# A change to a kernel

A Trainium2 kernel in Tile for eight cores. Each change is traced through the code before it is run; then its result is given, and at the end why.

## The inputs

From the reference program:

~~~python
kernel_name = 'mk_xattn_ffn_d1_seqx_r2_a49de9'
~~~

The reference program's inputs, by name, type and shape, before any split over the cores:

~~~text
x: bfloat16 [2, 2048, 512]
ctx_768: bfloat16 [2, 77, 384]
L0_xattn_Wq: bfloat16 [512, 512]
L0_xattn_Wk: bfloat16 [384, 512]
L0_xattn_Wv: bfloat16 [384, 512]
L0_xattn_Wo: bfloat16 [512, 512]
L0_xattn_bo: bfloat16 [512]
L0_ffn_gate_w: bfloat16 [8, 512]
L0_ffn_w1: bfloat16 [8, 512, 2048]
L0_ffn_w2: bfloat16 [8, 2048, 512]
~~~

## The kernel

This version passes the check below. Lines that stand in the diff are not repeated here, as marked.

~~~python
import numpy as np
import ml_dtypes
import concourse.bass as bass
from concourse import mybir
DT = mybir.dt
BF = DT.bfloat16
F32 = DT.float32
I32 = DT.int32
U32 = DT.uint32
ACT = mybir.ActivationFunctionType
OP = mybir.AluOpType
AX = mybir.AxisListType
ALL8 = ("core_a", "core_b", "hbm")
G = [list(range(8))]
NB, T, D, H, DH, NE, F, NK, CK = 2, 2048, 512, 8, 64, 8, 2048, 77, 384
K = 512
EPS = 1e-5
BIG = 4096.0
STEPS = [2.0**19, 2.0**14, 2.0**9, 2.0**4, 1.0]
def input_shard_spec():
    return {
        "x": (None, ALL8, None),
        "L0_ffn_w1": (ALL8, None, None),
        "L0_ffn_w2": (ALL8, None, None),
# ... lines 25 to 31 stand in the diff
    sel = np.zeros((128, H, NK))
    for h in range(H):
        sel[h, h, :] = -1.0
# ... lines 35 to 46 stand in the diff
        rows.append(np.arange(32) * s)
# ... lines 48 to 69 stand in the diff
        ctx_t = cst.tile([NK, NB, CK], BF, name="ctx_t")
        wq = cst.tile([128, 4, D], BF, name="wq")
        wkk = cst.tile([128, 3, D], BF, name="wkk")
        wv = cst.tile([128, 3, D], BF, name="wv")
        wo = cst.tile([128, 4, D], BF, name="wo")
        bo = cst.tile([128, D], BF, name="bo")
        gw = cst.tile([NE, D], BF, name="gw")
# ... lines 77 to 225 stand in the diff
            with tc.collective(replica_groups=G, shared_outs=[V[b][:]], sems=1) as cc:
                inc = cc.remote_dma_broadcast_einops(V[b][:], probs[b][:], remote_sem=cc.sems[0], rearrange="R p S t -> S p R t")
                cc.wait_inc(cc.sems[0], inc, acquire=[V[b][:]])
            agv = agd[b][:, :].rearrange("(r t p) d -> p r t d", p=128, t=2)
            with tc.collective(replica_groups=G, shared_outs=[agv], sems=1) as cc:
                inc = cc.remote_dma_broadcast_einops(agv, xl2[b][:], remote_sem=cc.sems[0], repeat="R p t d -> S p R t d")
                cc.wait_inc(cc.sems[0], inc, acquire=[agv])
        idx, gate = {}, {}
        def topk(b):
# ... lines 235 to 383 stand in the diff
        for b in range(NB):
            nc.sync.dma_start(
# ... lines 386 to 398 stand in the diff
~~~

## The check

Each version is built for the chip and then run in the instruction-level simulator with its race detector on. The run must end, and the outputs must be finite and agree with the reference within bounds. A version can fail by a data race, a semaphore race, a deadlock, NaN or inf, wrong values, a read of memory that it has not written, or a refusal by the build. The simulator fills memory that was never written with NaN and refuses most reads of bytes that still belong to an earlier tile. Tile gives a tile its slot at its first write; tiles of one tag take their slots in the order in which the code first writes them, while other ready work may be reordered; a deadlock over slots is found when the kernel is built.

## Change 1, to the kernel above

~~~diff
--- before.py
+++ after.py
@@ -25,7 +25,6 @@
     }
 def _const_bf():
     p = np.arange(128)
-    ident = np.eye(128)
     tri = (p[:, None] < p[None, :]).astype(np.float64)
     ones = np.ones((128, 128))
     iota = np.tile(p[None, :].astype(np.float64), (128, 1))
@@ -35,12 +34,10 @@
     vals = np.zeros((128, 16, 2))
     vals[:, :, 0] = np.arange(16)[None, :]
     vals[:, :, 1] = p[:, None]
-    oz = np.zeros((128, 2, 128))
-    oz[:, 0, :64] = 1.0
-    oz[:, 1, 64:] = 1.0
-    parts = [ident, tri, ones, iota, sel.reshape(128, -1), vals.reshape(128, -1), oz.reshape(128, -1)]
+    parts = [tri, ones, iota, vals.reshape(128, -1)]
     offs = np.cumsum([0] + [q.shape[1] for q in parts])
-    return np.concatenate(parts, 1).astype(ml_dtypes.bfloat16), [int(o) for o in offs]
+    bf = ml_dtypes.bfloat16
+    return np.eye(128).astype(bf), sel[:8].reshape(8, -1).astype(bf), np.concatenate(parts, 1).astype(bf), [int(o) for o in offs]
 def _const_f32():
     rows = []
     for r, s in enumerate(STEPS):
@@ -48,22 +45,34 @@
     for r, s in enumerate(STEPS):
         rows.append(np.full(32, s))
     return np.tile(np.concatenate(rows)[None, :], (128, 1)).astype(np.float32)
+def drain(g, n=10**6):
+    for _ in range(n):
+        if next(g, StopIteration) is StopIteration:
+            return False
+    return True
 def kernel(tc, ins, outs):
     nc = tc.nc
     x, ctx, out = ins["x"], ins["ctx_768"], outs[0]
-    cb_np, co = _const_bf()
+    id_np, sel_np, cb_np, co = _const_bf()
     cf_np = _const_f32()
+    id_d = nc.inline_tensor(id_np, name="idbf")
+    sel_d = nc.inline_tensor(sel_np, name="selbf")
     cb_d = nc.inline_tensor(cb_np, name="cbf")
     cf_d = nc.inline_tensor(cf_np, name="cf32")
     agd = [nc.dram_tensor(f"agd{b}", [T, D], BF) for b in range(NB)]
     dns = [nc.dram_tensor(f"dns{b}", [T, D], BF) for b in range(NB)]
+    ET = mybir.EngineType
     with (
         tc.sbuf_pool(name="cst", bufs=1) as cst,
         tc.sbuf_pool(name="wk", bufs=2) as wk,
         tc.psum_pool(name="pb", bufs=4) as pb,
         tc.psum_pool(name="pt", bufs=2) as pt,
         tc.psum_pool(name="ps", bufs=2) as ps,
+        tc.manual_schedule(engines={ET.PE, ET.DVE, ET.Activation, ET.Pool, ET.SP}),
     ):
+        V_, A_, P_, G_ = nc.vector, nc.scalar, nc.tensor, nc.gpsimd
+        identt = cst.tile([128, 128], BF, name="identt")
+        selt = cst.tile([8, H * NK], BF, name="selt")
         cb = cst.tile([128, cb_np.shape[1]], BF, name="cb")
         cf = cst.tile([128, cf_np.shape[1]], F32, name="cf")
         xt = cst.tile([128, NB, 2, D], BF, name="xt")
@@ -77,149 +86,193 @@
         w1 = cst.tile([128, 4, F], BF, name="w1")
         w2 = cst.tile([128, 16, D], BF, name="w2")
         zt = cst.tile([128, 2048], BF, name="zt")
+        warm = cst.tile([128, 512], BF, name="warm")
         nc.sync.dma_start(out=xt[:, 0], in_=x[0].rearrange("(t p) d -> p t d", p=128))
-        nc.scalar.dma_start(out=cb[:], in_=cb_d[:, :])
-        nc.sync.dma_start(out=ctx_t[:], in_=ctx[:, :, :].rearrange("b j c -> j b c"))
-        nc.scalar.dma_start(out=wkk[:], in_=ins["L0_xattn_Wk"][:, :].rearrange("(t p) f -> p t f", p=128))
+        nc.scalar.dma_start(out=identt[:], in_=id_d[:, :])
         nc.sync.dma_start(out=wq[:], in_=ins["L0_xattn_Wq"][:, :].rearrange("(t p) f -> p t f", p=128))
-        nc.scalar.dma_start(out=wv[:], in_=ins["L0_xattn_Wv"][:, :].rearrange("(t p) f -> p t f", p=128))
+        nc.scalar.dma_start(out=ctx_t[:], in_=ctx[:, :, :].rearrange("b j c -> j b c"))
+        nc.sync.dma_start(out=wkk[:], in_=ins["L0_xattn_Wk"][:, :].rearrange("(t p) f -> p t f", p=128))
+        nc.scalar.dma_start(out=selt[:], in_=sel_d[:, :])
+        nc.sync.dma_start(out=wv[:], in_=ins["L0_xattn_Wv"][:, :].rearrange("(t p) f -> p t f", p=128))
         nc.sync.dma_start(out=wo[:], in_=ins["L0_xattn_Wo"][:, :].rearrange("(t p) f -> p t f", p=128))
+        nc.sync.dma_start(out=bo[:], in_=ins["L0_xattn_bo"][:].unsqueeze(0).to_broadcast([128, D]))
+        nc.sync.dma_start(out=xt[:, 1], in_=x[1].rearrange("(t p) d -> p t d", p=128))
         nc.sync.dma_start(out=gw[:], in_=ins["L0_ffn_gate_w"][:, :])
-        nc.sync.dma_start(out=bo[:], in_=ins["L0_xattn_bo"][:].unsqueeze(0).to_broadcast([128, D]))
-        nc.scalar.dma_start(out=xt[:, 1], in_=x[1].rearrange("(t p) d -> p t d", p=128))
-        nc.scalar.dma_start(out=cf[:], in_=cf_d[:, :])
+        nc.sync.dma_start(out=cb[:], in_=cb_d[:, :])
+        nc.sync.dma_start(out=cf[:], in_=cf_d[:, :])
         for q in range(4):
             nc.sync.dma_start(out=w1[:, q], in_=ins["L0_ffn_w1"][0, q * 128 : (q + 1) * 128, :])
-        nc.gpsimd.memset(zt[:], 0.0)
-        ident = cb[:, co[0] : co[1]]
-        tri = cb[:, co[1] : co[2]]
-        ones = cb[:, co[2] : co[3]]
-        iota = cb[:, co[3] : co[4]]
-        sel = cb[:, co[4] : co[5]].rearrange("p (h j) -> p h j", h=H)
-        vals = cb[:, co[5] : co[6]].rearrange("p (c v) -> p c v", v=2)
-        oz = cb[:, co[6] : co[7]].rearrange("p (a m) -> p a m", a=2)
+        ident = identt[:]
+        tri = cb[:, co[0] : co[1]]
+        ones = cb[:, co[1] : co[2]]
+        iota = cb[:, co[2] : co[3]]
+        vals = cb[:, co[3] : co[4]].rearrange("p (c v) -> p c v", v=2)
+        sel = selt[:].rearrange("p (h j) -> p h j", h=H)
         iot = [cf[:, r * 32 : (r + 1) * 32] for r in range(5)]
+        V_.memset(warm[:], 0.0)
+        mhalf = cst.tile([128, 2], F32, name="mhalf")
+        kbd = cst.tile([128, NB, 4, 2 * NK], BF, name="kbd")
+        v1 = cst.tile([NK, NB, H, DH + 1], BF, name="v1")
+        G_.memset(mhalf[:], -0.5)
+        G_.memset(kbd[:], 0.0)
+        G_.memset(v1[:, :, :, DH : DH + 1], 1.0)
+        def warmup(n):
+            pw = pb.tile([128, 512], F32, name="pw", tag="big")
+            for _ in range(n):
+                P_.matmul(pw[:], lhsT=warm[:, 0:128], rhs=warm[:], start=True, stop=True)
         ctxT = cst.tile([128, 3, NB, NK], BF, name="ctxT")
-        for b in range(NB):
-            p_t = pt.tile([128, 3, 128], BF, name="p_t", tag="tr")
-            for t in range(3):
-                nc.tensor.transpose(p_t[:, t, :NK], ctx_t[:, b, t * 128 : (t + 1) * 128], ident[:NK, :NK])
-            nc.vector.tensor_copy(ctxT[:, :, b], p_t[:, :, :NK])
-        kbd = cst.tile([128, NB, 4, 2 * NK], BF, name="kbd")
-        vz = cst.tile([NK, NB, 4, 2, 128], BF, name="vz")
-        nc.gpsimd.memset(kbd[:], 0.0)
-        nc.gpsimd.memset(vz[:], 0.0)
-        for i in range(4):
-            pk = ps.tile([128, NB, NK], F32, name="pk", tag="s")
-            for t in range(3):
-                nc.tensor.matmul(
-                    pk[:].rearrange("p b j -> p (b j)"),
-                    lhsT=wkk[:, t, i * 128 : (i + 1) * 128],
-                    rhs=ctxT[:, t].rearrange("p b j -> p (b j)"),
-                    start=t == 0,
-                    stop=t == 2,
-                )
-            nc.vector.tensor_copy(kbd[0:64, :, i, 0:NK], pk[0:64])
-            nc.scalar.copy(kbd[64:128, :, i, NK : 2 * NK], pk[64:128])
-        for b in range(NB):
+        def ctx_transposes():
+            for b in range(NB):
+                p_t = pt.tile([128, 3, 128], BF, name="p_t", tag="tr")
+                for t in range(3):
+                    P_.transpose(p_t[:, t, :NK], ctx_t[:, b, t * 128 : (t + 1) * 128], ident[:NK, :NK])
+                A_.copy(ctxT[:, :, b], p_t[:, :, :NK])
+        def k_proj():
+            for i in range(4):
+                pk = ps.tile([128, NB, NK], F32, name="pk", tag="s")
+                for t in range(3):
+                    P_.matmul(
+                        pk[:].rearrange("p b j -> p (b j)"),
+                        lhsT=wkk[:, t, i * 128 : (i + 1) * 128],
+                        rhs=ctxT[:, t].rearrange("p b j -> p (b j)"),
+                        start=t == 0,
+                        stop=t == 2,
+                    )
+                V_.tensor_copy(kbd[0:64, :, i, 0:NK], pk[0:64])
+                A_.copy(kbd[64:128, :, i, NK : 2 * NK], pk[64:128])
+        def v_proj(b):
             pv = pb.tile([NK, D], F32, name="pv", tag="big")
             for t in range(3):
-                nc.tensor.matmul(pv[:], lhsT=ctxT[:, t, b], rhs=wv[:, t], start=t == 0, stop=t == 2)
-            pvv = pv[:].rearrange("p (i a d) -> p i a d", i=4, a=2)
-            nc.vector.tensor_copy(vz[:, b, :, 0, 0:64], pvv[:, :, 0])
-            nc.scalar.copy(vz[:, b, :, 1, 64:128], pvv[:, :, 1])
+                P_.matmul(pv[:], lhsT=ctxT[:, t, b], rhs=wv[:, t], start=t == 0, stop=t == 2)
+            A_.copy(v1[:, b, :, 0:DH], pv[:].rearrange("p (h d) -> p h d", h=H))
         gwT = cst.tile([128, 4, NE], BF, name="gwT")
-        pg = pt.tile([128, 4, NE], BF, name="pg", tag="tr")
-        for t in range(4):
-            nc.tensor.transpose(pg[:, t], gw[:, t * 128 : (t + 1) * 128], ident[:NE, :NE])
-        nc.vector.tensor_copy(gwT[:], pg[:])
+        def gw_transposes():
+            pg = pt.tile([128, 4, NE], BF, name="pg", tag="tr")
+            for t in range(4):
+                P_.transpose(pg[:, t], gw[:, t * 128 : (t + 1) * 128], ident[:NE, :NE])
+            A_.copy(gwT[:], pg[:])
         x1 = cst.tile([128, NB, 2, D], F32, name="x1")
-        def layernorm(dst, src):
-            st = wk.tile([128, 6], F32, name="st")
-            mv = wk.tile([128, 2], F32, name="mv")
-            rs = wk.tile([128, 1], F32, name="rs")
-            nc.vector.bn_stats(st[:], src)
-            nc.vector.bn_aggr(mv[:], st[:])
-            nc.vector.tensor_scalar(rs[:], mv[:, 1:2], EPS, None, op0=OP.add)
-            nc.gpsimd.tensor_tensor(rs[:], rs[:], mhalf[:], op=OP.pow)
-            nc.vector.tensor_scalar(dst, src, mv[:, 0:1], rs[:], op0=OP.subtract, op1=OP.mult)
-        mhalf = cst.tile([128, 1], F32, name="mhalf")
-        nc.gpsimd.memset(mhalf[:], -0.5)
-        def transpose_to(dst, src):
+        def add_bias(b):
+            for t in range(2):
+                G_.tensor_tensor(x1[:, b, t], xt[:, b, t], bo[:], op=OP.add)
+        def ln_stats(mv, rs, src):
+            st = wk.tile([128, 6], F32, name="st", bufs=4)
+            V_.bn_stats(st[:], src)
+            V_.bn_aggr(mv, st[:])
+            V_.tensor_scalar(rs, mv[:, 1:2], EPS, None, op0=OP.add)
+        def transpose_to(dst, src, cp):
             p_t = pt.tile([128, 4, 128], BF, name="p_t4", tag="tr")
             for t in range(4):
-                nc.tensor.transpose(p_t[:, t], src[:, t * 128 : (t + 1) * 128], ident)
-            nc.any.tensor_copy(dst, p_t[:])
-        probs = {}
-        xl2 = {}
+                P_.transpose(p_t[:, t], src[:, t * 128 : (t + 1) * 128], ident)
+            cp(dst, p_t[:])
+        vcp, acp = V_.tensor_copy, A_.copy
+        probs, xl2 = {}, {}
         def attention(b):
+            mv = wk.tile([128, 2, 2], F32, name="mv")
+            rs = wk.tile([128, 2], F32, name="rs")
+            for t in range(2):
+                ln_stats(mv[:, t], rs[:, t : t + 1], xt[:, b, t])
+            G_.tensor_tensor(rs[:], rs[:], mhalf[:], op=OP.pow)
+            yield "stats"
             xlT = wk.tile([128, 4, 256], BF, name="xlT")
             for t in range(2):
                 xl = wk.tile([128, D], BF, name="xl")
-                layernorm(xl[:], xt[:, b, t])
-                transpose_to(xlT[:, :, t * 128 : (t + 1) * 128], xl[:])
-                nc.gpsimd.tensor_tensor(x1[:, b, t], xt[:, b, t], bo[:], op=OP.add)
+                V_.tensor_scalar(xl[:], xt[:, b, t], mv[:, t, 0:1], rs[:, t : t + 1], op0=OP.subtract, op1=OP.mult)
+                transpose_to(xlT[:, :, t * 128 : (t + 1) * 128], xl[:], acp if t == 0 or b == 1 else vcp)
+            yield "xlT"
             qT = wk.tile([128, 4, 256], BF, name="qT")
             for i in range(4):
                 pq = pb.tile([128, 256], F32, name="pq", tag="big")
                 for t in range(4):
-                    nc.tensor.matmul(pq[:], lhsT=wq[:, t, i * 128 : (i + 1) * 128], rhs=xlT[:, t], start=t == 0, stop=t == 3)
-                nc.any.tensor_copy(qT[:, i], pq[:])
-            mT = wk.tile([128, 256], BF, name="mT")
-            for t in range(2):
-                mx = wk.tile([128, 128], BF, name="mx")
-                nc.gpsimd.memset(mx[:], 0.0)
+                    P_.matmul(pq[:], lhsT=wq[:, t, i * 128 : (i + 1) * 128], rhs=xlT[:, t], start=t == 0, stop=t == 3)
+                (acp if i % 2 == 0 or b == 1 else vcp)(qT[:, i], pq[:])
+            yield "q"
+            mT = wk.tile([8, 256], BF, name="mT")
+            p_m = pt.tile([8, 256], BF, name="p_m", tag="tr")
+            mx = wk.tile([128, 2, 8], BF, name="mx")
+            for t in range(2):
                 for hf in range(2):
                     psm = pb.tile([128, 4, NK], F32, name="psm", tag="big")
                     for i in range(2):
-                        nc.tensor.matmul(
+                        P_.matmul(
                             psm[:, 2 * i : 2 * i + 2].rearrange("p a j -> p (a j)"),
                             lhsT=qT[:, 2 * hf + i, t * 128 : (t + 1) * 128],
                             rhs=kbd[:, b, 2 * hf + i],
                             start=True,
                             stop=True,
                         )
-                    nc.vector.tensor_reduce(mx[:, 4 * hf : 4 * hf + 4], psm[:], axis=AX.X, op=OP.max)
-                p_m = pt.tile([128, 128], BF, name="p_m", tag="tr")
-                nc.tensor.transpose(p_m[:], mx[:], ident)
-                nc.any.tensor_copy(mT[:, t * 128 : (t + 1) * 128], p_m[:])
-            aT = wk.tile([128, 4, 256], BF, name="aT")
+                    V_.tensor_reduce(mx[:, t, 4 * hf : 4 * hf + 4], psm[:], axis=AX.X, op=OP.max)
+                yield f"max{t}"
+            for t in range(2):
+                P_.transpose(p_m[:, t * 128 : (t + 1) * 128], mx[:, t], ident)
+            acp(mT[:], p_m[:])
+            yield "mT"
+            eT = []
             for i in range(4):
                 pe_ = pb.tile([NK, 2, 256], F32, name="pe_", tag="big")
                 for a in range(2):
-                    nc.tensor.matmul(pe_[:, a], lhsT=kbd[:, b, i, a * NK : (a + 1) * NK], rhs=qT[:, i], start=True, stop=False)
-                    nc.tensor.matmul(pe_[:, a], lhsT=sel[:, 2 * i + a], rhs=mT[:], start=False, stop=True)
-                eT = wk.tile([NK, 2, 256], BF, name="eT")
-                nc.scalar.activation(eT[:], pe_[:], ACT.Exp, scale=DH**-0.5)
-                pa = pb.tile([128, 2, 256], F32, name="pa", tag="big")
-                for a in range(2):
-                    nc.tensor.matmul(pa[:, 0], lhsT=vz[:, b, i, a], rhs=eT[:, a], start=a == 0, stop=a == 1)
-                for a in range(2):
-                    nc.tensor.matmul(pa[:, 1], lhsT=oz[:NK, a], rhs=eT[:, a], start=a == 0, stop=a == 1)
-                rc = wk.tile([128, 256], F32, name="rc")
-                nc.vector.reciprocal(rc[:], pa[:, 1])
-                nc.vector.tensor_tensor(aT[:, i], pa[:, 0], rc[:], op=OP.mult)
-            pp = wk.tile([128, NE, 2], F32, name="pp")
+                    P_.matmul(pe_[:, a], lhsT=kbd[:, b, i, a * NK : (a + 1) * NK], rhs=qT[:, i], start=True, stop=False)
+                    P_.matmul(pe_[:, a], lhsT=sel[:, 2 * i + a], rhs=mT[:], start=False, stop=True)
+                e = wk.tile([NK, 2, 256], BF, name="eT", bufs=4)
+                A_.activation(e[:], pe_[:], ACT.Exp, scale=DH**-0.5)
+                eT.append(e)
+            yield "exp"
+            at = wk.tile([128, 2, H, DH], BF, name="at")
+            for hf in range(2):
+                for t in range(2):
+                    po = pb.tile([128, 4, DH + 1], F32, name="pav", tag="big")
+                    for h in range(4):
+                        hh = 4 * hf + h
+                        P_.matmul(po[:, h], lhsT=eT[hh // 2][:, hh % 2, t * 128 : (t + 1) * 128], rhs=v1[:, b, hh], start=True, stop=True)
+                    rc = wk.tile([128, 4], F32, name="rc", bufs=4)
+                    V_.reciprocal(rc[:], po[:, :, DH])
+                    V_.tensor_tensor(
+                        at[:, t, 4 * hf : 4 * hf + 4],
+                        po[:, :, 0:DH],
+                        rc[:].unsqueeze(2).to_broadcast([128, 4, DH]),
+                        op=OP.mult,
+                    )
+                    yield f"av{hf}{t}"
+            aT = wk.tile([128, 4, 256], BF, name="aT")
+            for t in range(2):
+                transpose_to(aT[:, :, t * 128 : (t + 1) * 128], at[:, t].rearrange("p h d -> p (h d)"), acp)
+                yield f"aT{t}"
             xl2[b] = wk.tile([128, 2, D], BF, name="xl2")
+            mv = wk.tile([128, 2, 2], F32, name="mv2")
+            rs = wk.tile([128, 2], F32, name="rs2")
+            pys = []
             for t in range(2):
                 py = pb.tile([128, D], F32, name="py", tag="big")
                 for i in range(4):
-                    nc.tensor.matmul(py[:], lhsT=aT[:, i, t * 128 : (t + 1) * 128], rhs=wo[:, i], start=i == 0, stop=i == 3)
-                nc.vector.tensor_tensor(x1[:, b, t], py[:], x1[:, b, t], op=OP.add)
-                layernorm(xl2[b][:, t], x1[:, b, t])
+                    P_.matmul(py[:], lhsT=aT[:, i, t * 128 : (t + 1) * 128], rhs=wo[:, i], start=i == 0, stop=i == 3)
+                pys.append(py)
+            for t in range(2):
+                V_.tensor_tensor(x1[:, b, t], pys[t][:], x1[:, b, t], op=OP.add)
+                yield f"x1{t}"
+                ln_stats(mv[:, t], rs[:, t : t + 1], x1[:, b, t])
+                G_.tensor_tensor(rs[:, t : t + 1], rs[:, t : t + 1], mhalf[:, 0:1], op=OP.pow)
+                yield f"ln2{t}"
+            psc = ps.tile([128, 2, NE], F32, name="psc", tag="s")
+            for t in range(2):
+                V_.tensor_scalar(xl2[b][:, t], x1[:, b, t], mv[:, t, 0:1], rs[:, t : t + 1], op0=OP.subtract, op1=OP.mult)
                 x2T = wk.tile([128, 4, 128], BF, name="x2T")
-                transpose_to(x2T[:], xl2[b][:, t])
-                psc = ps.tile([128, NE], F32, name="psc", tag="s")
+                transpose_to(x2T[:], xl2[b][:, t], acp)
                 for i in range(4):
-                    nc.tensor.matmul(psc[:], lhsT=x2T[:, i], rhs=gwT[:, i], start=i == 0, stop=i == 3)
-                m8 = wk.tile([128, 1], F32, name="m8")
-                s8 = wk.tile([128, 1], F32, name="s8")
-                e8 = wk.tile([128, NE], F32, name="e8")
-                nc.vector.tensor_reduce(m8[:], psc[:], axis=AX.X, op=OP.max, negate=True)
-                nc.scalar.activation(e8[:], psc[:], ACT.Exp, bias=m8[:], accum_out=s8[:])
-                nc.vector.reciprocal(s8[:], s8[:])
-                nc.vector.tensor_scalar(pp[:, :, t], e8[:], s8[:], None, op0=OP.mult)
+                    P_.matmul(psc[:, t], lhsT=x2T[:, i], rhs=gwT[:, i], start=i == 0, stop=i == 3)
+                yield f"x2T{t}"
+            m8 = wk.tile([128, 2], F32, name="m8")
+            s8 = wk.tile([128, 2], F32, name="s8")
+            e8 = wk.tile([128, 2, NE], F32, name="e8")
+            V_.tensor_reduce(m8[:], psc[:], axis=AX.X, op=OP.max, negate=True)
+            for t in range(2):
+                A_.activation(e8[:, t], psc[:, t], ACT.Exp, bias=m8[:, t : t + 1], accum_out=s8[:, t : t + 1])
+            V_.reciprocal(s8[:], s8[:])
+            pp = wk.tile([128, NE, 2], F32, name="pp")
+            V_.tensor_tensor(
+                pp[:].rearrange("p e t -> p t e"), e8[:], s8[:].unsqueeze(2).to_broadcast([128, 2, NE]), op=OP.mult
+            )
             probs[b] = pp
+            yield "probs"
         V = {}
         def exchange(b):
             V[b] = cst.tile([128, 8, 2], F32, name=f"V{b}")
@@ -235,149 +288,224 @@
             v = V[b][:].rearrange("p r t -> p (r t)")
             ki = wk.tile([128, 16], I32, name="ki")
             kf = wk.tile([128, 16], F32, name="kf")
-            nc.vector.tensor_scalar(ki[:], v.bitcast(I32), 6, None, op0=OP.logical_shift_right)
-            nc.vector.tensor_copy(kf[:], ki[:])
             ws = wk.tile([128, 6, 32], F32, name="ws")
-            nc.vector.tensor_copy(ws[:, 0:5], cf[:, 160:320].rearrange("p (r c) -> p r c", r=5))
-            nc.vector.memset(ws[:, 0, 0:1], 0.0)
-            kb = kf[:].unsqueeze(2).to_broadcast([128, 16, 32])
+            V_.tensor_copy(ws[:, 0:5], cf[:, 160:320].rearrange("p (r c) -> p r c", r=5))
+            V_.memset(ws[:, 0, 0:1], 0.0)
+            V_.tensor_scalar(ki[:], v.bitcast(I32), 6, None, op0=OP.logical_shift_right)
+            V_.tensor_copy(kf[:], ki[:])
+            df = {}
+            for r in range(1, 5):
+                nt = 16 if r == 4 else 32
+                df[r] = wk.tile([128, 16, 32], F32, name=f"df{r}", bufs=1)
+                G_.tensor_tensor(
+                    df[r][:, :, :nt],
+                    kf[:].unsqueeze(2).to_broadcast([128, 16, nt]),
+                    iot[r][:, :nt].unsqueeze(1).to_broadcast([128, 16, nt]),
+                    op=OP.subtract,
+                )
+            vv = wk.tile([128, 16, 4], BF, name="vv")
             for r in range(5):
                 nt = 16 if r == 4 else 32
                 cmp = wk.tile([128, 16, 32], BF, name="cmp")
-                nc.vector.scalar_tensor_tensor(
-                    cmp[:, :, :nt],
-                    iot[r][:, :nt].unsqueeze(1).to_broadcast([128, 16, nt]),
-                    ws[:, r, 0:1],
-                    kf[:].unsqueeze(2).to_broadcast([128, 16, nt]),
-                    op0=OP.add,
-                    op1=OP.is_le,
-                )
+                if r == 0:
+                    V_.tensor_tensor(
+                        cmp[:],
+                        kf[:].unsqueeze(2).to_broadcast([128, 16, 32]),
+                        iot[0].unsqueeze(1).to_broadcast([128, 16, 32]),
+                        op=OP.is_ge,
+                    )
+                    V_.tensor_copy(vv[:, :, 0:2], vals)
+                    V_.tensor_copy(vv[:, :, 2], v)
+                    V_.tensor_tensor(vv[:, :, 3], v, vv[:, :, 2], op=OP.subtract)
+                else:
+                    V_.tensor_scalar(cmp[:, :, :nt], df[r][:, :, :nt], ws[:, r, 0:1], None, op0=OP.is_ge)
+                yield f"cmp{r}"
                 pc = ps.tile([128, 32], F32, name="pc", tag="s")
                 for j in range(16):
-                    nc.tensor.matmul(pc[:, :nt], lhsT=ones, rhs=cmp[:, j, :nt], start=j == 0, stop=j == 15)
+                    P_.matmul(pc[:, :nt], lhsT=ones, rhs=cmp[:, j, :nt], start=j == 0, stop=j == 15)
                 jk = wk.tile([128, 32], F32, name="jk")
-                nc.vector.scalar_tensor_tensor(
+                V_.scalar_tensor_tensor(
                     jk[:, :nt], pc[:, :nt], float(K), ws[:, r, :nt], op0=OP.is_ge, op1=OP.mult, accum_out=ws[:, r + 1, 0:1]
                 )
             th = ws[:, 5, 0:1]
             m = wk.tile([128, 2, 16], BF, name="m")
-            nc.vector.tensor_scalar(m[:, 0], kf[:], th, None, op0=OP.is_gt)
-            nc.vector.tensor_scalar(m[:, 1], kf[:], th, None, op0=OP.is_equal)
+            V_.tensor_scalar(m[:, 0], kf[:], th, None, op0=OP.is_gt)
+            V_.tensor_scalar(m[:, 1], kf[:], th, None, op0=OP.is_equal)
             cs = wk.tile([128, 2, 16], F32, name="cs")
             for a in range(2):
-                nc.vector.tensor_tensor_scan(cs[:, a], ones[:, :16], m[:, a], 0.0, op0=OP.mult, op1=OP.add)
+                V_.tensor_tensor_scan(cs[:, a], ones[:, :16], m[:, a], 0.0, op0=OP.mult, op1=OP.add)
             ce = wk.tile([128, 2, 16], BF, name="ce")
-            nc.vector.tensor_tensor(ce[:], cs[:], m[:], op=OP.subtract)
+            V_.tensor_tensor(ce[:], cs[:], m[:], op=OP.subtract)
             ci = wk.tile([128, 1], BF, name="ci")
-            nc.vector.tensor_copy(ci[:], cs[:, 0, 15:16])
+            V_.tensor_copy(ci[:], cs[:, 0, 15:16])
+            yield "masks"
             pf = ps.tile([128, 33], F32, name="pf", tag="s")
-            nc.tensor.matmul(pf[:, 0:32], lhsT=tri, rhs=m[:].rearrange("p a c -> p (a c)"), start=True, stop=False)
-            nc.tensor.matmul(pf[:, 0:32], lhsT=ones, rhs=ce[:].rearrange("p a c -> p (a c)"), start=False, stop=True)
-            nc.tensor.matmul(pf[:, 32:33], lhsT=ones, rhs=ci[:], start=True, stop=True)
+            P_.matmul(pf[:, 0:32], lhsT=tri, rhs=m[:].rearrange("p a c -> p (a c)"), start=True, stop=False)
+            P_.matmul(pf[:, 0:32], lhsT=ones, rhs=ce[:].rearrange("p a c -> p (a c)"), start=False, stop=True)
+            P_.matmul(pf[:, 32:33], lhsT=ones, rhs=ci[:], start=True, stop=True)
             ng = wk.tile([128, 1], F32, name="ng")
-            nc.vector.tensor_scalar(ng[:], pf[:, 32:33], -BIG, None, op0=OP.add)
+            V_.tensor_scalar(ng[:], pf[:, 32:33], -BIG, None, op0=OP.add)
             sa = wk.tile([128, 16], F32, name="sa")
             sb_ = wk.tile([128, 16], F32, name="sb_")
             si = wk.tile([128, 16], I32, name="si")
-            nc.vector.scalar_tensor_tensor(sa[:], pf[:, 0:16], -BIG, m[:, 0], op0=OP.add, op1=OP.mult)
-            nc.vector.scalar_tensor_tensor(sb_[:], pf[:, 16:32], ng[:], m[:, 1], op0=OP.add, op1=OP.mult)
-            nc.vector.scalar_tensor_tensor(si[:], sa[:], BIG, sb_[:], op0=OP.add, op1=OP.add)
+            V_.scalar_tensor_tensor(sa[:], pf[:, 0:16], -BIG, m[:, 0], op0=OP.add, op1=OP.mult)
+            V_.scalar_tensor_tensor(sb_[:], pf[:, 16:32], ng[:], m[:, 1], op0=OP.add, op1=OP.mult)
+            V_.scalar_tensor_tensor(si[:], sa[:], BIG, sb_[:], op0=OP.add, op1=OP.add)
             sp = wk.tile([128, 16], I32, name="sp")
             s_t = wk.tile([128, 16], I32, name="s_t")
             spb = wk.tile([128, 16], BF, name="spb")
             stb = wk.tile([128, 16], BF, name="stb")
-            nc.vector.tensor_scalar(sp[:], si[:], 127, None, op0=OP.bitwise_and)
-            nc.vector.tensor_scalar(s_t[:], si[:], 7, None, op0=OP.logical_shift_right)
-            nc.vector.tensor_copy(spb[:], sp[:])
-            nc.vector.tensor_copy(stb[:], s_t[:])
-            ohp = wk.tile([128, 16, 128], BF, name="ohp")
-            nc.vector.tensor_tensor(
-                ohp[:],
-                iota.unsqueeze(1).to_broadcast([128, 16, 128]),
-                spb[:].unsqueeze(2).to_broadcast([128, 16, 128]),
-                op=OP.is_equal,
-            )
+            V_.tensor_scalar(sp[:], si[:], 127, None, op0=OP.bitwise_and)
+            V_.tensor_scalar(s_t[:], si[:], 7, None, op0=OP.logical_shift_right)
+            V_.tensor_copy(spb[:], sp[:])
+            V_.tensor_copy(stb[:], s_t[:])
             oht = wk.tile([128, 16, 4], BF, name="oht")
-            nc.vector.tensor_tensor(
+            V_.tensor_tensor(
                 oht[:],
                 iota[:, 0:4].unsqueeze(1).to_broadcast([128, 16, 4]),
                 stb[:].unsqueeze(2).to_broadcast([128, 16, 4]),
                 op=OP.is_equal,
             )
-            vv = wk.tile([128, 16, 4], BF, name="vv")
-            nc.vector.tensor_copy(vv[:, :, 0:2], vals)
-            nc.vector.tensor_copy(vv[:, :, 2], v)
-            nc.vector.tensor_tensor(vv[:, :, 3], v, vv[:, :, 2], op=OP.subtract)
             rh = wk.tile([128, 16, 4, 4], BF, name="rh")
-            nc.vector.tensor_tensor(
+            V_.tensor_tensor(
                 rh[:],
                 oht[:].unsqueeze(2).to_broadcast([128, 16, 4, 4]),
                 vv[:].unsqueeze(3).to_broadcast([128, 16, 4, 4]),
                 op=OP.mult,
             )
+            ohp = wk.tile([128, 128, 16], BF, name="ohp")
+            for hf in range(2):
+                V_.tensor_tensor(
+                    ohp[:, :, hf * 8 : hf * 8 + 8],
+                    iotm[:],
+                    spb[:, hf * 8 : hf * 8 + 8].unsqueeze(1).to_broadcast([128, 128, 8]),
+                    op=OP.is_equal,
+                )
+            yield "ohp"
             po = ps.tile([128, 4, 4], F32, name="po", tag="s")
             for c in range(16):
-                nc.tensor.matmul(
+                P_.matmul(
                     po[:].rearrange("p v t -> p (v t)"),
-                    lhsT=ohp[:, c],
+                    lhsT=ohp[:, :, c],
                     rhs=rh[:, c].rearrange("p v t -> p (v t)"),
                     start=c == 0,
                     stop=c == 15,
                 )
             os_ = wk.tile([128, 4, 4], F32, name="os_")
-            nc.vector.tensor_copy(os_[:], po[:])
+            V_.tensor_copy(os_[:], po[:])
             idx[b] = wk.tile([128, 4], U32, name="idx")
             gate[b] = wk.tile([128, 4], F32, name="gate")
-            nc.vector.scalar_tensor_tensor(idx[b][:], os_[:, 0], 128.0, os_[:, 1], op0=OP.mult, op1=OP.add)
-            nc.vector.tensor_tensor(gate[b][:], os_[:, 2], os_[:, 3], op=OP.add)
-        xinT = {}
+            V_.scalar_tensor_tensor(idx[b][:], os_[:, 0], 128.0, os_[:, 1], op0=OP.mult, op1=OP.add)
+            V_.tensor_tensor(gate[b][:], os_[:, 2], os_[:, 3], op=OP.add)
+            yield "idx"
+        iotm = cst.tile([128, 128, 8], BF, name="iotm")
+        def make_iotm():
+            V_.tensor_copy(iotm[:], iota.unsqueeze(2).to_broadcast([128, 128, 8]))
+        xinT, xi = {}, {}
         def gather(b):
             xinT[b] = wk.tile([128, 4, K], BF, name="xinT")
             for t in range(4):
-                xi = wk.tile([128, D], BF, name="xi", bufs=4)
-                nc.gpsimd.indirect_dma_start(
-                    out=xi[:],
+                xi[b, t] = wk.tile([128, D], BF, name="xi", bufs=4)
+                G_.indirect_dma_start(
+                    out=xi[b, t][:],
                     out_offset=None,
                     in_=agd[b][:, :],
                     in_offset=bass.IndirectOffsetOnAxis(ap=idx[b][:, t : t + 1], axis=0),
                 )
-                transpose_to(xinT[b][:, :, t * 128 : (t + 1) * 128], xi[:])
-        def ffn(b):
-            hT = wk.tile([128, 16, K], BF, name="hT")
+        def gather_T(b, t):
+            transpose_to(xinT[b][:, :, t * 128 : (t + 1) * 128], xi[b, t][:], vcp)
+        def ffn1_tile0(b, hT):
+            for g4 in range(4):
+                ph = pb.tile([128, 4, 128], F32, name="ph0", tag="big")
+                for f in range(4):
+                    for t in range(4):
+                        P_.matmul(
+                            ph[:, f],
+                            lhsT=w1[:, t, (g4 * 4 + f) * 128 : (g4 * 4 + f + 1) * 128],
+                            rhs=xinT[b][:, t, 0:128],
+                            start=t == 0,
+                            stop=t == 3,
+                        )
+                A_.activation(hT[:, g4 * 4 : g4 * 4 + 4, 0:128], ph[:], ACT.Gelu)
+                yield "f0"
+        def ffn1(b, hT, lo):
+            n = K - lo
             for f in range(16):
                 ph = pb.tile([128, K], F32, name="ph", tag="big")
                 for t in range(4):
-                    nc.tensor.matmul(ph[:], lhsT=w1[:, t, f * 128 : (f + 1) * 128], rhs=xinT[b][:, t], start=t == 0, stop=t == 3)
-                nc.scalar.activation(hT[:, f], ph[:], ACT.Gelu)
+                    P_.matmul(ph[:, :n], lhsT=w1[:, t, f * 128 : (f + 1) * 128], rhs=xinT[b][:, t, lo:], start=t == 0, stop=t == 3)
+                A_.activation(hT[:, f, lo:], ph[:, :n], ACT.Gelu)
+                yield "f1"
+        def ffn2(b, hT):
             for t in range(4):
                 p2 = pb.tile([128, D], F32, name="p2", tag="big")
                 for f in range(16):
-                    nc.tensor.matmul(p2[:], lhsT=hT[:, f, t * 128 : (t + 1) * 128], rhs=w2[:, f], start=f == 0, stop=f == 15)
+                    P_.matmul(p2[:], lhsT=hT[:, f, t * 128 : (t + 1) * 128], rhs=w2[:, f], start=f == 0, stop=f == 15)
+                    if f % 4 == 3:
+                        yield "f2"
                 ys = wk.tile([128, D], BF, name="ys", bufs=4)
-                nc.vector.tensor_scalar(ys[:], p2[:], gate[b][:, t : t + 1], None, op0=OP.mult)
-                nc.gpsimd.indirect_dma_start(
+                V_.tensor_scalar(ys[:], p2[:], gate[b][:, t : t + 1], None, op0=OP.mult)
+                G_.indirect_dma_start(
                     out=dns[b][:, :],
                     out_offset=bass.IndirectOffsetOnAxis(ap=idx[b][:, t : t + 1], axis=0),
                     in_=ys[:],
                     in_offset=None,
                 )
-        def combine(b):
-            a2 = cst.tile([128, 8, 2, D], BF, name="a2")
-            with tc.collective(replica_groups=G, shared_outs=[a2[:]], sems=1) as cc:
-                inc = cc.remote_dma_broadcast_einops(a2[:], dns[b][:, :], remote_sem=cc.sems[0], rearrange="R (S t p) d -> S p R t d", sizes={"S": 8, "t": 2, "p": 128})
-                cc.wait_inc(cc.sems[0], inc, acquire=[a2[:]])
-            fin = wk.tile([128, 2, D], BF, name="fin")
+        a2, fin = {}, {}
+        def combine_send(b):
+            a2[b] = cst.tile([128, 8, 2, D], BF, name="a2")
+            with tc.collective(replica_groups=G, shared_outs=[a2[b][:]], sems=1) as cc:
+                inc = cc.remote_dma_broadcast_einops(a2[b][:], dns[b][:, :], remote_sem=cc.sems[0], rearrange="R (S t p) d -> S p R t d", sizes={"S": 8, "t": 2, "p": 128})
+                cc.wait_inc(cc.sems[0], inc, acquire=[a2[b][:]])
+        def reduce_dve(b):
+            xv = x1[:, b].rearrange("p t d -> p (t d)")
+            for r in range(7):
+                V_.tensor_tensor(xv, xv, a2[b][:, r].rearrange("p t d -> p (t d)"), op=OP.add)
+                yield "red"
+            fin[b] = wk.tile([128, 2, D], BF, name="fin")
+            V_.tensor_tensor(fin[b][:].rearrange("p t d -> p (t d)"), xv, a2[b][:, 7].rearrange("p t d -> p (t d)"), op=OP.add)
+        def reduce_pe(b):
+            fin[b] = wk.tile([128, 2, D], BF, name="fin")
             for t in range(2):
                 pr = pb.tile([128, D], F32, name="pr", tag="big")
                 for r in range(8):
-                    nc.tensor.matmul(pr[:], lhsT=ident, rhs=a2[:, r, t], start=r == 0, stop=r == 7)
-                nc.vector.tensor_tensor(fin[:, t], pr[:], x1[:, b, t], op=OP.add)
+                    P_.matmul(pr[:], lhsT=ident, rhs=a2[b][:, r, t], start=r == 0, stop=r == 7)
+                V_.tensor_tensor(fin[b][:, t], pr[:], x1[:, b, t], op=OP.add)
+        def finish(b):
             al = cst.tile([128, 8, 2, D], BF, name="al")
             with tc.collective(replica_groups=G, shared_outs=[al[:]], sems=1) as cc:
-                inc = cc.remote_dma_broadcast_einops(al[:], fin[:], remote_sem=cc.sems[0], repeat="R p t d -> S p R t d")
+                inc = cc.remote_dma_broadcast_einops(al[:], fin[b][:], remote_sem=cc.sems[0], repeat="R p t d -> S p R t d")
                 cc.wait_inc(cc.sems[0], inc, acquire=[al[:]])
             nc.sync.dma_start(out=out[b].rearrange("(r t p) d -> p r t d", r=8, t=2), in_=al[:])
-        attention(0)
+        def until(g, name):
+            for s in g:
+                if s == name:
+                    return
+        a0, a1 = attention(0), attention(1)
+        warmup(8)
+        until(a0, "stats")
+        warmup(3)
+        until(a0, "xlT")
+        ctx_transposes()
+        until(a0, "q")
+        k_proj()
+        add_bias(0)
+        until(a0, "max1")
+        v_proj(0)
+        until(a0, "exp")
+        until(a1, "stats")
+        until(a0, "aT0")
+        gw_transposes()
+        until(a0, "aT1")
+        add_bias(1)
+        until(a0, "x10")
+        until(a1, "xlT")
+        until(a0, "ln21")
+        until(a1, "q")
+        v_proj(1)
+        until(a0, "probs")
+        make_iotm()
+        G_.memset(zt[:], 0.0)
         exchange(0)
         for q in range(4):
             nc.sync.dma_start(out=w2[:, q * 4 : (q + 1) * 4], in_=ins["L0_ffn_w2"][0, q * 512 : (q + 1) * 512, :].rearrange("(t p) d -> p t d", p=128))
@@ -386,13 +514,45 @@
                 out=dns[b][:, :].rearrange("(p s t) d -> p s (t d)", p=128, s=4),
                 in_=zt[:].unsqueeze(1).to_broadcast([128, 4, 2048]),
             )
-        topk(0)
+        until(a1, "exp")
+        t0 = topk(0)
+        for _ in range(6):
+            drain(t0, 1)
+            drain(a1, 1)
+        until(t0, "idx")
         gather(0)
-        attention(1)
+        hT0 = wk.tile([128, 16, K], BF, name="hT")
+        until(a1, "probs")
         exchange(1)
-        topk(1)
-        gather(1)
-        ffn(0)
-        combine(0)
-        ffn(1)
-        combine(1)
+        gather_T(0, 0)
+        f0 = ffn1_tile0(0, hT0)
+        drain(f0)
+        for t in range(1, 4):
+            gather_T(0, t)
+        def other():
+            t1 = topk(1)
+            yield from t1
+            gather(1)
+            for _ in range(6):
+                yield
+            for t in range(4):
+                gather_T(1, t)
+                yield
+        def ffn0():
+            yield from ffn1(0, hT0, 128)
+            yield from ffn2(0, hT0)
+        o, f = other(), ffn0()
+        drain(f, 3)
+        while drain(o, 1):
+            drain(f, 2)
+        drain(f)
+        combine_send(0)
+        hT1 = wk.tile([128, 16, K], BF, name="hT")
+        f = ffn1(1, hT1, 0)
+        drain(f)
+        drain(reduce_dve(0))
+        finish(0)
+        drain(ffn2(1, hT1))
+        combine_send(1)
+        reduce_pe(1)
+        finish(1)
~~~

### Trace

1. The diff, in order.
 - Constants: `ident` and `sel` leave `cb` for `identt` [128,128] and `selt` [8,616]. `oz` goes, and `cb` is now 128+128+128+32 = 416 columns.
 - Pools are unchanged (`cst` bufs=1, `wk` bufs=2, `pb` 4, `pt` 2, `ps` 2). `tc.manual_schedule` is added over five engines, and `drain` is added.
 - Setup: DMA order changes; `warm`, `v1` and a two-column `mhalf` arrive; `vz` goes; `warmup` uses tag "big".
 - Attention becomes a generator: `eT` bufs=4, `at`, `rc` bufs=4 [128,4], `mT` [8,256], `p_m` [8,256], `psc` [128,2,8] on tag "s".
 - Top-k: `df1..df4` with bufs=1 on Pool, `ohp` [128,128,16], `iotm` [128,128,8].
 - FFN is split into tile 0 and the rest; combine is split into `combine_send`, `reduce_dve`/`reduce_pe` and `finish`.
 - The driver interleaves the generators.

2. Constant offsets. `parts = [tri, ones, iota, vals...]` gives co = 0,128,256,384,416, and the views use co[0]..co[4] in that order. `sel[:8]` keeps rows 0..7, the only rows holding -1. The matmul `lhsT=sel[:, 2 * i + a], rhs=mT[:]` contracts over 8 partitions on both sides. `acp(mT[:], p_m[:])` writes all 8×256 of `mT`, and two 128-column transposes fill `p_m`. No unwritten row is read.

3. Softmax rewrite. `v1` column 64 is 1.0 from `G_.memset(v1[:, :, :, DH : DH + 1], 1.0)`, and columns 0..63 come from `v_proj(b)`. `v_proj(0)` is issued before `until(a0, "exp")`; `v_proj(1)` before a1 reaches its first av stage. `po` holds 4×65×4 = 1040 B, one bank. Its four groups open and close one after another, so a later start cannot spoil an unfinished sum. `po[:, :, DH]` is the denominator and the division is right. `V_.tensor_tensor` has one PSUM input, `po`, and one SBUF input, `rc`: legal.

4. Could PSUM slots deadlock under a fixed order? Tag "s": `psc` lives from its first matmul to the two Exp reads. For a0, `until(a0, "ln21")` stops before it and `until(a0, "probs")` runs through it with nothing between. For a1, the six paired trips end at "masks" and "aT1". Top-k(0) then finishes its `pf` and `po`, and only then does `until(a1, "probs")` open `psc`. No `pc` falls inside a `psc` lifetime.

5. Tag "big": `py` holds two of four slots across "x10", where `until(a1, "xlT")` uses only tag "tr". In `ffn2`, `p2` stays open across "f2" yields, while `other` uses "s" and "tr". Each `pav`, `psm` and `ph` is read before the next yield. The slots close here.

6. SBUF tags shared by a0 and a1. `eT` has four slots; a1's four come after a0's "probs", whose av reads are past. `xl` takes two for a0, then two for a1 after a0's transposes. `df` bufs=1 serves t0, then t1, well after t0's `cmp4`. `xi` bufs=4: `gather(1)` follows all four `gather_T(0, t)`. No circular wait appears.

7. Top-k arithmetic. `kf` is at most 0x3F800000>>6, about 16.6M, below 2^24, so `kf - iota >= ws` agrees exactly with the former `iota + ws <= kf`. Round 0 compares without `ws`, where it was 0. `iotm` is written by `make_iotm()` before `t0` runs. `ohp[:, :, c]` has 128 columns at step 16, and both halves of c are written.

8. FFN. `ffn1_tile0` writes `hT` columns 0:128 for all 16 f; `ffn1(0, hT0, 128)` writes 128:512; batch 1 uses lo=0. `reduce_dve(0)` adds r=0..6 into `x1` and r=7 into `fin`: eight shards, complete. `a2` for both batches shares one `cst` slot; `reduce_dve(0)` is issued before `combine_send(1)`, and `acquire=[a2[b][:]]` names the bytes.

9. Space in bytes per partition, rounded to 32. Does `cst` fit with the grown `wk`?
 - `cst`: identt 256, selt 1248, cb 832, cf 1280, xt 4096, ctx_t 1536, wq 4096, wkk 3072, wv 3072, wo 4096, bo 1024, gw 1024, w1 16384, w2 16384, zt 4096, warm 1024, mhalf 32, kbd 2464, v1 2080, ctxT 928, gwT 64, x1 8192, V0+V1 128, iotm 2048, a2 16384, al 16384. Sum 112224.
 - `wk`, large tags with their bufs: xlT 4096, xl 2048, qT 4096, mT 1024, eT 4096, at 4096, aT 4096, xl2 4096, x2T 2048, ws 1536, df1..4 8192, cmp 2048, ohp 8192, rh 1024, xinT 8192, xi 4096, hT 32768, ys 4096, fin 4096. Sum 103936.
 - `wk`, small tags (st, mv, rs, mv2, rs2, mx, rc, m8, s8, e8, pp, ki, kf, vv, jk, m, cs, ce, ci, ng, sa, sb_, si, sp, s_t, spb, stb, oht, os_, idx, gate): 3648.
 - Total 219808.

10. The limit. The Trainium skill's SBUF page gives 224 KiB active per partition less 16 KiB for the DMA descriptor scratch, about 208 KiB = 212992 B. The kernel keeps `indirect_dma_start` on Pool, which needs that scratch. 219808 - 212992 = 6816 B over.

11. Cross-check on the earlier version, which must fit. `cst`: cb 2832 and vz 4096, without identt, selt, warm, v1 and iotm, gives about 111.7 KB. `wk`: no `df` and no `at`, `eT` 2048, `rc` 2048, `mx` 512, about 92.2 KB large plus some 3.4 KB small. The total is near 207.2 KB, below 212992. The same count therefore admits the old kernel and rejects the new one; the growth is mainly df 8192, at 4096, eT 2048, iotm 2048.

12. Could lifetimes recover the space? Each tag holds its own `bufs` slots within its pool, and both pools stay open for the whole kernel, so `df` and `hT` do not overlay.

13. Weighing. Dataflow, PSUM slots and arithmetic close. The one fault found is the SBUF total, met at build time before any run, on every schedule. The remaining doubt is whether the full 16 KiB carveout is charged: without it, 219808 would fit in 229376. The forecast is a refusal for lack of space.

Verdict before the run: the build refuses it (chance of passing: 30 in 100).

### Result

The version was refused by the build.

~~~text
ValueError: Not enough space for pool "wk" with 105.0625 kb per partition, max_allocated=0 in MemoryType.SB. There was 98.25 kb per partition left
Pool allocated at kernel.py:82
~~~

## Trying a fix

Steps 9 and 10 found it: 103936 + 3648 = 107584 B is the message's 105.0625 kb for "wk", 6976 B above the 98.25 kb left. A repair must free that; `hT` at bufs=1 frees 16384 B, since `hT0` is finished before `hT1` is written.

~~~diff
--- before.py
+++ after.py
@@ -522,5 +522,5 @@
         until(t0, "idx")
         gather(0)
-        hT0 = wk.tile([128, 16, K], BF, name="hT")
+        hT0 = wk.tile([128, 16, K], BF, name="hT", bufs=1)
         until(a1, "probs")
         exchange(1)
@@ -548,5 +548,5 @@
         drain(f)
         combine_send(0)
-        hT1 = wk.tile([128, 16, K], BF, name="hT")
+        hT1 = wk.tile([128, 16, K], BF, name="hT", bufs=1)
         f = ffn1(1, hT1, 0)
         drain(f)
~~~

Pool "wk" falls to 91200 B, or 89.0625 kb, below 98.25 kb. The first Gelu into `hT1` now waits for the last `ffn2(0, hT0)` matmul, which the driver issues before any `ffn1(1, hT1, 0)` matmul, so no slot cycle arises. The remaining risk is a fault that the refusal hid in the fixed order, the collectives or the rewritten arithmetic, none of which has run yet. Chance of passing: 77 in 100.

The patched version passed the check.

The run confirms that "wk" at 89.0625 kb fits and that no later fault stops the patched version, which was not run on a chip. The patch cures the fault. It gives up the second `hT` slot, but no overlap in this order: the matmuls of `ffn1(1, hT1, 0)` already follow those of `ffn2(0, hT0)`. One slot each for `ohp` and `xlT` plus a half-size `df4` would free 7168 B, also enough; no run tested that.

## Why change 1 failed

Each `wk` tag reserves its `bufs` slots for the pool's whole life, and `wk` must fit in what is left once `cst` is placed. The message's total for the pool bears this out.

The diff adds `df1` to `df4` (8192 B) and `at` (4096 B), and raises `eT` from two slots to four (2048 B more). In `cst` it adds `iotm`, `v1`, `selt` and `warm` among others, while `vz` and the larger `cb` go, so `cst` grows by only 544 B. The growth of `wk` is what sets the fault off. Before the change the two pools came to 207040 B, 5792 B below the 212832 B that the message implies, and that margin let `hT` keep two slots. The change adds 12224 B to `wk` and 544 B to `cst`, which is 6976 B more than the margin.

On a chip. The build refuses this version, so no program exists and nothing reaches a chip.

The trace in hindsight. Steps 9 and 10 decided it, and the `wk` sum of step 9 holds exactly. Step 10's "6816 B over" is false: the message's two figures differ by 6976 B. The listed `cst` tiles recount to 112224 B, so the message implies 160 B less room than 212992 B; no printed line accounts for that. Step 13 doubted "whether the full 16 KiB carveout is charged". The result settles this: 100608 + 112224 = 212832 B, so the room is near 208 KiB, not 224. Step 11's estimate for the old kernel, near 207.2 KB, is slightly high: its small `wk` tags come to 3200 B, not some 3.4 KB. Step 5's "`py` holds two of four slots across "x10"" is false: `pys[0]` has its last read before that yield, so only `pys[1]` is still to be read, and the step's conclusion stands. Steps 4 to 8 found no other fault, and the patched version passed with the lines they discuss unchanged except for the slot count of `hT`.

To carry over. When a change adds work tiles or raises `bufs`, sum every tag's padded bytes times its slots across all open SBUF pools against about 208 KiB. Without `offset=`, tiles with disjoint lifetimes under different tags still count in full.
